# A change to a kernel

A Trainium2 kernel in raw Bass. Each change is traced through the code before it is run; then its result is given, and at the end why.

## The inputs

The reference program's inputs, by name, type and shape:

~~~text
x: float32 [100000, 64]
src: int32 [25000]
dst: int32 [25000]
edge_attr_2: float32 [25000, 2]
edge_weight: float32 [25000]
L0_gnn_W1: float32 [192, 64]
L0_gnn_b1: float32 [64]
L0_gnn_g1: float32 [64]
L0_gnn_be1: float32 [64]
L0_gnn_W2: float32 [64, 64]
L0_gnn_b2: float32 [64]
L0_gnn_g2: float32 [64]
L0_gnn_be2: float32 [64]
L0_gnn_W3: float32 [64, 64]
L0_gnn_b3: float32 [64]
L0_gnn_g3: float32 [64]
L0_gnn_be3: float32 [64]
L0_gnn_W4: float32 [64, 64]
L0_gnn_b4: float32 [64]
L0_gnn_g4: float32 [64]
L0_gnn_be4: float32 [64]
L1_gnn_Wf1: float32 [130, 64]
L1_gnn_bf1: float32 [64]
L1_gnn_Ws1: float32 [130, 64]
L1_gnn_bs1: float32 [64]
L1_gnn_gamma1: float32 [64]
L1_gnn_beta1: float32 [64]
L1_gnn_Wf2: float32 [130, 64]
L1_gnn_bf2: float32 [64]
L1_gnn_Ws2: float32 [130, 64]
L1_gnn_bs2: float32 [64]
L1_gnn_gamma2: float32 [64]
L1_gnn_beta2: float32 [64]
~~~

## The kernel

This version passes the check below. Parts that the changes do not touch are left out, as marked.

~~~python
import concourse.bass as bass
from concourse import mybir
from contextlib import ExitStack
F32 = mybir.dt.float32
BF16 = mybir.dt.bfloat16
I32 = mybir.dt.int32
ALU = mybir.AluOpType
ACT = mybir.ActivationFunctionType
AX = mybir.AxisListType
N, E, D = 100000, 25000, 64
P = 125
PN = 128
MAIN = N // PN * PN
NCOL = N // PN + 1
ECOL = E // P
GC = 8
W = GC * D
GT = 4
EG = ECOL // GT
Q = 4
BW = Q * W
BLK = 32
NB = (NCOL + BLK - 1) // BLK
LASTC = NCOL - BLK * (NB - 1)
STREAM = [(NB + 1) // 2, NB // 2]
TURNS = STREAM[0] + 1
FIRST_SPARE = N + PN
AHEAD = 25
UC = 16
UW = UC * D
NU = (NCOL + UC - 1) // UC
KA, KB = 112, P - 112
ZC = 26
ZR = 31 * ZC
NT = 128 * ZR
EPS = 1e-5
LAYERS = 4
STEPS = 2 * LAYERS
MAGIC = float(0x5F3759DF)
def wait(eng, sem, value):
    if isinstance(value, int) and value <= 0:
        return
    eng.wait_ge(sem, value)
def past(n, k):
    return not isinstance(n, int) or n >= k
def exists(j, u):
    return not isinstance(j, int) or 0 <= j < STREAM[u]
def unit(k, j):
    k, j = (k, j) if k >= 0 else (k + STEPS, j - 1)
    return (k % 2, k // 2, j) if exists(j, k % 2) else None
def landed(k, m):
    return 16 * k + 16 + (16 if isinstance(m, int) and m == NB - 1 else 0)
def final(j, u):
    return 32 if isinstance(j, int) and 2 * j + u == NB - 1 else 16
def nth(l, j, q):
    return Q * LAYERS * j + Q * l + q + 1
class Steps:
    def __init__(self, eng, sem):
        self.eng, self.sem, self.base, self.start, self.count, self.per, self.groups = eng, sem, 0, 0, 0, 0, 0
        self.last = None
    def begin(self, n):
        if self.groups == 1:
            self.per = self.count
        self.groups += 1
        written_out = isinstance(n, int) and isinstance(self.last, int)
        self.last = n
        if isinstance(n, int) and n == 0:
            self.start = self.base
        elif written_out:
            self.start = self.start + self.count
        else:
            self.start = n * self.per + self.base
        self.count = 0
    def phase(self):
        self.base = self.start + self.count
        self.start, self.count, self.groups = self.base, 0, 0
    def __call__(self, ins):
        self.count += 1
        ins.then_inc(self.sem, 1)
        self.eng.wait_ge(self.sem, self.start + self.count)
def by_pairs(eng, total, body, ahead=1, first=2):
    for g in range(first):
        body(g, g % 2)
    end = 2 * ((total - ahead) // 2)
    with eng.Fori(first // 2, end // 2) as h:
        body(2 * h, 0)
        body(2 * h + 1, 1)
    for g in range(end, total):
        body(g, g % 2)
def one_behind(eng, total, front, back):
    def body(g, parity):
        front(g, parity)
        if past(g, 1):
            back(g - 1, 1 - parity)
    by_pairs(eng, total, body, first=4)
    back(total - 1, (total - 1) % 2)
def gnn_kernel(nc, x, src, dst, attr, ew, mlp, conv, out, y_tab, x1_tab, agg_tab):
    ctx = ExitStack()
    with ctx:
        def sb(name, shape, dt=F32):
            return ctx.enter_context(nc.sbuf_tensor(name, shape, dt))
        def sem(name):
            return ctx.enter_context(nc.semaphore(name))
        def main(t):
            return t[0:MAIN, :].rearrange("(p c) d -> p (c d)", p=PN)
        ident = sb("ident", [128, 128])
        ones = sb("ones", [128, 128])
# ... lines 108 to 116 left out
        w_cen = sb("w_cen", [128, 5, D])
        w_blk = sb("w_blk", [128, LAYERS, 128])
        b_raw = sb("b_raw", [3, LAYERS, D])
        b_sum = sb("b_sum", [3, LAYERS])
        b_mean = sb("b_mean", [3, LAYERS])
        b_cen = sb("b_cen", [3, LAYERS, D])
        b_part = sb("b_part", [3, 3, LAYERS, D], BF16)
        b_rest = sb("b_rest", [3, 2, LAYERS, D])
        b_sel = sb("b_sel", [3, 3, LAYERS, D])
        b_row = sb("b_row", [3, LAYERS, GC, D], BF16)
        gain = sb("gain", [128, LAYERS])
        shift = sb("shift", [128, LAYERS])
        w_fs = sb("w_fs", [128, 2, 128])
        w_at = sb("w_at", [3 * GT, 2, GT * 128])
# ... lines 131 to 157 left out
        def carve(name, n, width):
            views[name] = [area[:, at[0] + k * width:at[0] + (k + 1) * width] for k in range(n)]
            at[0] += n * width
# ... lines 161 to 193 left out
        psum = [ctx.enter_context(nc.psum_tensor(f"bank{k}", [128, 512], F32)) for k in range(8)]
# ... lines 195 to 206 left out
        S = {name: sem(name) for name in names}
        block = ctx.enter_context(nc.Block())
        def halves(eng, dst_ap, src_ap, done):
            eng.dma_start(dst_ap[0:KA], src_ap[0:KA]).then_inc(done, 16)
            eng.dma_start(dst_ap[KA:P], src_ap[KA:P]).then_inc(done, 16)
        def block_parts(tab, tile, m):
            lanes = min(PN, tab.shape[0] - MAIN)
            if m < NB - 1:
                return [(main(tab)[:, m * BW:(m + 1) * BW], tile)]
            w = (LASTC - 1) * D
            return [(main(tab)[:, m * BW:m * BW + w], tile[:, 0:w]),
                    (tab[MAIN:MAIN + lanes, :], tile[0:lanes, w:w + D])]
        def unit_parts(tab, tile, m):
            if not isinstance(m, int) or m < NU - 1:
                return [(main(tab)[:, bass.ds(m * UW, UW)], tile)]
            w = (LASTC - 1) * D
            return [(main(tab)[:, m * UW:m * UW + w], tile[:, 0:w]), (tab[MAIN:MAIN + PN, :], tile[:, w:w + D])]
        def load_block(eng, tile, tab, m, done):
            for there, here in block_parts(tab, tile, m):
                eng.dma_start(here, there).then_inc(done, 16)
        def store_block(eng, tab, tile, m, done):
            for there, here in block_parts(tab, tile, m):
                eng.dma_start(there, here).then_inc(done, 16)
        def b8(ap):
            return ap.unsqueeze(2).to_broadcast([ap.shape[0], ap.shape[1], D])
        def cols(ap):
            return ap.rearrange("p (c d) -> p c d", d=D)
        N_ZERO = 16 * ZC
        SETUP_POOL = 5
        N_LOADS_W = 1 + LAYERS * 3
        N_LOADS_CONV = 2 * (2 * (1 + 2 * GT) + 2)
# ... lines 238 to 242 left out
        D_PE = 20
# ... lines 244 to 247 left out
        def _(sp):
# ... lines 249 to 252 left out
            def load_w(dst_ap, src_ap):
                sp.dma_start(dst_ap, src_ap).then_inc(S["loads_g"], 16)
# ... lines 255 to 260 left out
            def load_conv(dst_ap, src_ap):
                sp.dma_start(dst_ap, src_ap).then_inc(S["loads_conv"], 16)
            def load_convs(i):
                c = conv[i]
                for h, (wn, bn) in enumerate((("Wf", "bf"), ("Ws", "bs"))):
                    load_conv(w_fs[:, i, h * D:(h + 1) * D], c[wn][0:128, :])
                    for k in range(GT):
                        to = slice(k * 128 + h * D, k * 128 + (h + 1) * D)
                        load_conv(w_at[3 * k:3 * k + 2, i, to], c[wn][128:130, :])
                        load_conv(w_at[3 * k + 2:3 * k + 3, i, to], c[bn].unsqueeze(0))
                for k, name in enumerate(("gamma", "beta")):
                    load_conv(bn_gb[:, i, k, :], c[name].unsqueeze(0).to_broadcast([128, D]))
# ... lines 273 to 281 left out
            def clear(tab, k, done):
                v = tab.rearrange("(p c) d -> p (c d)", p=128)
                w = ZR // ZC * D
                sp.dma_start(v[:, k * w:(k + 1) * w], zeros).then_inc(done, 16)
            def load_z(j, u):
                if j:
                    sp.wait_ge(S[f"m_zn{u}"], nth(0, j - 1, Q - 1))
                else:
                    sp.wait_ge(S["a_scattered"], 32 * ECOL)
                load_block(sp, y_in[u], y_tab, 2 * j + u, S[f"m_y{u}"])
            def load_x(j, u):
                if j >= 2:
                    sp.wait_ge(S[f"m_stored{u}"], 16 * (j - 1))
                load_block(sp, x_in[j % 2][u], x, 2 * j + u, S[f"m_x{u}{j % 2}"])
# ... lines 296 to 320 left out
                    def load_unit(m):
                        for name, tab, tiles in (("r_x", x1_tab, r_x), ("r_a", agg_tab[0], r_a)):
                            for there, here in unit_parts(tab, tiles[m % 2], m):
                                sp.dma_start(here, there).then_inc(S[f"{name}{m % 2}"], 16)
# ... lines 325 to 334 left out
            def load_last(m):
                if m >= 4:
                    sp.wait_ge(S["f_out"], Q * (m - 3))
                for tab, tiles in ((x1_tab, l_x1), (y_tab, l_r), (agg_tab[1], l_a2)):
                    load_block(sp, tiles[m % 4], tab, m, S[f"f_in{m % 4}"])
# ... lines 340 to 347 left out
            for b in range(2):
                sp.wait_ge(S[f"f_stored{b}"], 16 * STREAM[b] + (16 if (NB - 1) % 2 == b else 0))
        @block.gpsimd
        def _(pool):
# ... lines 352 to 362 left out
            g.iota(spare_i[:, :, :].rearrange("p e (h k) -> p e h k", k=2), pattern=[[2 * P, 2], [0, GT // 2], [P, 2]], base=FIRST_SPARE, channel_multiplier=1)\
                .then_inc(S["iota_done"], 1)
            def waits(*pairs):
                for sem_, x in pairs:
                    wait(pool, sem_, x)
                pool.sem_inc(S["pool_passed"], 1)
            def gather(tab, b, e, k, done):
                g.indirect_dma_start(
                    out=rows[:, b, k, e, :], out_offset=None, in_=tab[0:N, :],
                    in_offset=bass.IndirectOffsetOnAxis(ap=g_idx[:, b, e, k:k + 1], axis=0),
                    compute_op=ALU.bypass).then_inc(done, 16)
            def scatter(tab, b, e, k, done):
                g.indirect_dma_start(
                    out=tab[:, :], out_offset=bass.IndirectOffsetOnAxis(ap=s_idx[:, b, e, k:k + 1], axis=0),
                    in_=vals[:, b, k, e, :], in_offset=None, compute_op=ALU.add).then_inc(done, 16)
            def a_gather(t, e):
                n, k = t // GT, t % GT
                if k == 0 and e == 0 and n >= 2:
                    pool.wait_ge(S[f"a_rows{n % 2}"], 128 * (n // 2))
                g.indirect_dma_start(
                    out=area[0:P, (2 * t + e) * D:(2 * t + e + 1) * D], out_offset=None, in_=x[0:N, :],
                    in_offset=bass.IndirectOffsetOnAxis(ap=end_i[:, e, t:t + 1], axis=0),
                    compute_op=ALU.bypass).then_inc(S[f"a_rows{n % 2}"], 16)
            def a_scatter(t, e):
                g.indirect_dma_start(
                    out=y_tab[:, :], out_offset=bass.IndirectOffsetOnAxis(ap=to_i[:, e, t:t + 1], axis=0),
                    in_=vals[:, t // GT % 2, t % GT, e, :], in_offset=None, compute_op=ALU.add)\
                    .then_inc(S["a_scattered"], 16)
            pool.wait_ge(S["loads_ends"], 64)
# ... lines 392 to 396 left out
            for t in range(ECOL):
                if t % GT == 0:
                    pool.wait_ge(S["a_sidx"], t // GT + 1)
                if t % 2 == 0:
                    waits((S["a_vals"], t // 2 + 1), (S["a_scattered"], 32 * t))
                for e in range(2):
                    a_scatter(t, e)
# ... lines 404 to 406 left out
                for t_, e in ahead[left:upto]:
                    a_gather(t_, e)
                left = max(left, min(upto, len(ahead)))
            assert left == len(ahead)
            step = Steps(pool, S["pool_step"])
            def inv_std(st, done):
                total, var, t, y = (st[:, k, :] for k in range(4))
                def scaled(o, i_, m, c):
                    return g.tensor_scalar(out=o, in0=i_, scalar1=m, scalar2=c, op0=ALU.mult, op1=ALU.add)
                def times(o, x_, y_):
                    return g.tensor_tensor(out=o, in0=x_, in1=y_, op=ALU.mult)
                def held(ins):
                    step(ins)
                    pool.sem_inc(S["pool_passed"], 1)
                held(scaled(var, total, 1.0 / D, EPS))
                step(scaled(y.bitcast(I32), var.bitcast(I32), -0.5, MAGIC))
                step(times(t, y, y))
                held(times(t, t, var))
                step(scaled(total, t, 0.375, -1.25))
                held(times(total, total, t))
                step(g.tensor_scalar(out=total, in0=total, scalar1=1.875, scalar2=1.0, op0=ALU.add, op1=ALU.mult))
                step(times(y, y, total))
                step(times(t, y, y))
                held(times(t, t, var))
                step(scaled(t, t, -0.5, 1.5))
                times(y, y, t).then_inc(done, 1)
            def m_turn(j, jp):
                step.begin(j)
                for k in range(STEPS):
                    if unit(k, j):
                        u, l, _ = unit(k, j)
                        waits((S[f"m_zss{u}"], nth(l, j, Q - 1)),)
                        inv_std(m_stat[:, u, :, :], S[f"m_rstd{u}"])
            by_pairs(pool, TURNS, m_turn, ahead=3)
            step.phase()
            for u in range(2):
                pool.wait_ge(S[f"m_stored{u}"], 16 * STREAM[u] + (16 if (NB - 1) % 2 == u else 0))
            for i in range(2):
                tab = x1_tab if i == 0 else agg_tab[0]
                def c_gathers(n, b, k, tab=tab):
                    for e in range(2):
                        gather(tab, b, e, k, S[f"c_rows{b}"])
                base = i * EG
                if i:
                    pool.wait_ge(S["c_xc"], base)
                    pool.wait_ge(S["c_scattered"], 16 * ECOL)
                for n in range(2):
                    pool.wait_ge(S["c_idx"], base + n + 1)
                    for k in range(GT):
                        c_gathers(n, n, k)
                pool.wait_ge(S["agg_clear"], N_ZERO * 2)
                def c_group(n, b, i=i, base=base, c_gathers=c_gathers):
                    more = not isinstance(n, int) or n + 2 < EG
                    if more:
                        waits((S["c_idx"], base + n + 3), (S["c_xc"], base + n + 1))
                    for k in range(GT):
                        if more:
                            c_gathers(n + 2, b, k)
                        if past(n, 1):
                            c_scatter(n - 1, 1 - b, k)
                def c_scatter(n, b, k, i=i, base=base):
                    if k == 0:
                        waits((S["c_sidx"], base + n + 1), (S["c_vals"], base + n + 1))
                    if k % 2 == 0:
                        waits((S["c_scattered"], 16 * (GT * (base + n) + k)),)
                    scatter(agg_tab[i], b, 0, k, S["c_scattered"])
                by_pairs(pool, EG, c_group)
                for k in range(GT):
                    c_scatter(EG - 1, (EG - 1) % 2, k)
        def newton(step, var, y, t):
            v = nc.vector
            step(v.tensor_scalar(out=y.bitcast(I32), in0=var.bitcast(I32), scalar1=-0.5, scalar2=MAGIC,
                                 op0=ALU.mult, op1=ALU.add))
            for _ in range(3):
                step(v.scalar_tensor_tensor(out=t, in0=y, scalar=-0.5, in1=y, op0=ALU.mult, op1=ALU.mult))
                step(v.tensor_tensor(out=t, in0=t, in1=var, op=ALU.mult))
                step(v.scalar_tensor_tensor(out=y, in0=t, scalar=1.5, in1=y, op0=ALU.add, op1=ALU.mult))
        def pair(rows_b):
            return rows_b.rearrange("p k e d -> p (k e) d")
        @block.vector
        def _(dve):
# ... lines 488 to 495 left out
            def p_front(m):
                dve.wait_ge(S[f"p_x{m % 3}"], landed(m // 3, m))
                step(v.tensor_reduce(out=f_stat[:, 0, :], in_=cols(pre_x[m % 3]), axis=AX.X, op=ALU.add))
                step(v.tensor_scalar(out=f_stat[:, 0, :], in0=f_stat[:, 0, :], scalar1=1.0 / D, scalar2=None,
                                     op0=ALU.mult))
                v.tensor_tensor(out=cols(pre_x[m % 3]), in0=cols(pre_x[m % 3]), in1=b8(f_stat[:, 0, :]),
                                op=ALU.subtract).then_inc(S["p_xc"], 1)
            def p_back(m):
                dve.wait_ge(S["p_sq"], m + 1)
                v.tensor_reduce(out=f_stat[:, 2, :], in_=cols(pre_sq), axis=AX.X, op=ALU.add)\
                    .then_inc(S["p_ss"], 1)
                dve.wait_ge(S["p_ss"], m + 1)
                step(v.tensor_scalar(out=f_stat[:, 3, :], in0=f_stat[:, 2, :], scalar1=1.0 / D, scalar2=EPS,
                                     op0=ALU.mult, op1=ALU.add))
                newton(step, f_stat[:, 3, :], f_stat[:, 4, :], f_stat[:, 5, :])
                for q in range(Q):
                    part = cols(pre_x[m % 3][:, q * W:(q + 1) * W])
                    v.scalar_tensor_tensor(out=part, in0=part, scalar=0.0, in1=b8(f_stat[:, 4, q * GC:(q + 1) * GC]),
                                           op0=ALU.max, op1=ALU.mult).then_inc(S["p_nrm"], 1)
            p_front(0)
            dve.wait_ge(S["loads_w"], 16 * N_LOADS_W)
            step(v.tensor_reduce(out=w_sum[:, :], in_=w_raw[:, :, :], axis=AX.X, op=ALU.add))
            step(v.tensor_scalar(out=w_mean[:, :], in0=w_sum[:, :], scalar1=1.0 / D, scalar2=None, op0=ALU.mult))
            step(v.tensor_tensor(out=w_cen[:, :, :], in0=w_raw[:, :, :], in1=b8(w_mean[:, :]), op=ALU.subtract))
            dve.wait_ge(S["w_zero"], 3)
            step(v.tensor_copy(w_blk[0:D, :, 0:D], w_cen[0:D, 1:5, :]))
            step(v.tensor_copy(w_blk[D:128, :, D:128], w_cen[D:128, 1:5, :]))
            step(v.tensor_reduce(out=b_sum[:, :], in_=b_raw[:, :, :], axis=AX.X, op=ALU.add))
            step(v.tensor_scalar(out=b_mean[:, :], in0=b_sum[:, :], scalar1=1.0 / D, scalar2=None, op0=ALU.mult))
            step(v.tensor_tensor(out=b_cen[:, :, :], in0=b_raw[:, :, :], in1=b8(b_mean[:, :]), op=ALU.subtract))
            step(v.tensor_copy(b_part[:, 0], b_cen[:, :, :]))
# ... lines 527 to 529 left out
            step(v.tensor_copy(b_part[:, 2], b_rest[:, 1]))
            step(v.tensor_scalar(out=b_sel[:, 0], in0=b_part[:, 0], scalar1=ident[0:3, 0:1], scalar2=None,
                                 op0=ALU.mult))
            for k in (1, 2):
                step(v.scalar_tensor_tensor(out=b_sel[:, k], in0=b_part[:, k], scalar=ident[0:3, k:k + 1],
                                            in1=b_sel[:, k - 1], op0=ALU.mult, op1=ALU.add))
            for l in range(LAYERS):
                step(v.tensor_copy(b_row[:, l], b_sel[:, 2, l].unsqueeze(1).to_broadcast([3, GC, D])))
            v.tensor_copy(b_sum[0:1, 0:1], b_mean[0:1, 0:1]).then_inc(S["w_ready"], 1)
# ... lines 539 to 550 left out
            def a_group(n, b):
# ... lines 552 to 555 left out
                step(v.tensor_reduce(out=st[:, 0, :], in_=ends, axis=AX.X, op=ALU.add))
                step(v.tensor_scalar(out=st[:, 1, :], in0=st[:, 0, :], scalar1=1.0 / D, scalar2=None,
                                     op0=ALU.mult))
                v.tensor_tensor(out=cols(xc[:, b]), in0=ends, in1=b8(st[:, 1, :]),
# ... lines 560 to 579 left out
                        newton(step, st[:, 3, :], st[:, 4, :], st[:, 5, :])
                        step(v.tensor_tensor(out=st[:, 6, :].rearrange("p (k e) -> p k e", e=2),
                                             in0=st[:, 4, :].rearrange("p (k e) -> p k e", e=2),
                                             in1=ew_s[:, bass.ds(GT * n, GT)].unsqueeze(2)
                                             .to_broadcast([P, GT, 2]), op=ALU.mult))
                        wait(dve, S["a_t"], 2 * (n - 1))
                        v.scalar_tensor_tensor(out=pair(hw[:, b]), in0=cols(xc[:, b]), scalar=0.0,
                                               in1=b8(st[:, 6, :]), op0=ALU.max, op1=ALU.mult)\
                            .then_inc(S["a_hw"], 1)
                tmp = r_tmp[:, b]
                step(v.tensor_tensor(out=tmp[:, 0], in0=spare[:, :, :], in1=e_key[:, b], op=ALU.subtract))
                step(v.scalar_tensor_tensor(out=tmp[:, 1], in0=repeat[:, b], scalar=1.0, in1=tmp[:, 0],
                                            op0=ALU.min, op1=ALU.mult))
                v.tensor_tensor(out=to_i[:, :, bass.ds(GT * n, GT)], in0=tmp[:, 1], in1=e_key[:, b], op=ALU.add)\
                    .then_inc(S["a_sidx"], 1)
            by_pairs(dve, EG, a_group)
            step.phase()
            def reduce_sq(u, l, j, q):
                dve.wait_ge(S[f"m_zsq{u}"], nth(l, j, q))
                v.tensor_reduce(out=m_stat[:, u, 0, q * GC:(q + 1) * GC], in_=cols(z_sq[u][:, q * W:(q + 1) * W]),
                                axis=AX.X, op=ALU.add).then_inc(S[f"m_zss{u}"], 1)
            def scale(u, l, j, q):
                dve.wait_ge(S[f"m_rstd{u}"], LAYERS * j + l + 1)
                wait(dve, S[f"m_zt{u}"], nth(l, j, q) - Q)
                z = y_in[u][:, q * W:(q + 1) * W] if l == 0 else psum[4 * u + q][:, :]
                v.tensor_tensor(out=cols(z_nrm[u][:, q * W:(q + 1) * W]), in0=cols(z),
                                in1=b8(m_stat[:, u, 3, q * GC:(q + 1) * GC]), op=ALU.mult)\
                    .then_inc(S[f"m_zn{u}"], 1)
            def m_turn(j, jp):
                for k in range(STEPS):
                    u, l = k % 2, k // 2
                    if l == 0 and exists(j - 1, u):
                        for q in range(Q):
                            c = slice(q * W, (q + 1) * W)
                            dve.wait_ge(S[f"m_back{u}"], Q * (j - 1) + q + 1)
                            if q == 0:
                                dve.wait_ge(S[f"m_x{u}{1 - jp}"], 8 * j + 8 * jp - 16 + final(j - 1, u))
                            v.tensor_tensor(out=x_in[1 - jp][u][:, c], in0=psum[4 * u + q][:, :],
                                            in1=x_in[1 - jp][u][:, c], op=ALU.add).then_inc(S[f"m_out{u}"], 1)
                    this, before = unit(k, j), unit(k - 1, j)
                    for q in range(Q):
                        if this:
                            reduce_sq(*this, q)
                        if before:
                            scale(*before, q)
            by_pairs(dve, TURNS, m_turn, ahead=3)
            step.phase()
            def offset_row(i):
                row_step.begin(i)
                offs = bn_s[0:3, i, 1, :]
                part, rest, sel = t_part[:, :, i], t_rest[:, :, i], t_sel[:, :, i]
                row_step(v.tensor_copy(part[:, 0], offs))
                row_step(v.tensor_tensor(out=rest[:, 0], in0=offs, in1=part[:, 0], op=ALU.subtract))
                row_step(v.tensor_copy(part[:, 1], rest[:, 0]))
                row_step(v.tensor_tensor(out=rest[:, 1], in0=rest[:, 0], in1=part[:, 1], op=ALU.subtract))
                row_step(v.tensor_copy(part[:, 2], rest[:, 1]))
                row_step(v.tensor_scalar(out=sel[:, 0], in0=part[:, 0], scalar1=ident[0:3, 0:1], scalar2=None,
                                         op0=ALU.mult))
                for k in (1, 2):
                    row_step(v.scalar_tensor_tensor(out=sel[:, k], in0=part[:, k], scalar=ident[0:3, k:k + 1],
                                                    in1=sel[:, k - 1], op0=ALU.mult, op1=ALU.add))
                v.tensor_copy(t_row[:, i], sel[:, 2].unsqueeze(1).to_broadcast([3, GC, D])).then_inc(S["r_row"], 1)
            def f_result(m):
                for q in range(Q):
                    c = slice(q * W, (q + 1) * W)
                    dve.wait_ge(S["f_sum"], Q * m + q + 1)
                    if m >= 2:
                        dve.wait_ge(S[f"f_stored{m % 2}"], 16 * (m // 2))
                    v.scalar_tensor_tensor(out=blk[m % 2][:, c], in0=psum[4 * (m % 2) + q][:, :], scalar=0.0,
                                           in1=l_x1[m % 4][:, c], op0=ALU.max, op1=ALU.add).then_inc(S["f_out"], 1)
            for i in range(2):
# ... lines 651 to 653 left out
                def c_front(n, b, i=i, base=base):
# ... lines 655 to 658 left out
                    if i == 0:
                        step(v.tensor_reduce(out=st[:, 0, :], in_=pair(rows[:, b]), axis=AX.X, op=ALU.add))
                        step(v.tensor_scalar(out=st[:, 1, :], in0=st[:, 0, :], scalar1=1.0 / D, scalar2=None,
                                             op0=ALU.mult))
                        v.tensor_tensor(out=cols(xc[:, b]), in0=pair(rows[:, b]), in1=b8(st[:, 1, :]),
                                        op=ALU.subtract).then_inc(S["c_xc"], 1)
                    else:
                        v.tensor_tensor(out=cols(xc[:, b]), in0=pair(rows[:, b]),
                                        in1=bn_s[0:P, 0, 0, :].unsqueeze(1).to_broadcast([P, GC, D]),
# ... lines 668 to 676 left out
                    if i == 0:
# ... lines 678 to 684 left out
                        v.scalar_tensor_tensor(out=pair(hw[:, b]), in0=cols(xc[:, b]), scalar=0.0,
                                               in1=b8(st[:, 4, :]), op0=ALU.max, op1=ALU.mult)\
                            .then_inc(S["c_hw"], 1)
                    else:
                        dve.wait_ge(S["c_xc"], c + 1)
                        step(v.tensor_tensor(out=sq[:, b], in0=xc[:, b],
# ... lines 691 to 695 left out
                def c_back(n, b, base=base):
# ... lines 697 to 699 left out
                    z = psum[4 + b][0:P, :].rearrange("p (k w) -> p k w", w=128)
                    back(v.tensor_scalar(out=dve_e[:, 0], in0=act_e[:, 0], scalar1=1.0, scalar2=None,
                                         op0=ALU.add))
                    back(v.reciprocal(out=dve_e[:, 1], in_=dve_e[:, 0]))
# ... lines 704 to 731 left out
                def c_back_and_unit(n, b, c_back=c_back):
                    c_back(n, b)
                    if not isinstance(n, int) or n < NU:
                        if isinstance(n, int) and n == 0:
                            offset_row(0)
                        r_front(n, b)
# ... lines 738 to 762 left out
                step(v.tensor_tensor(out=bn_w[:, 4:6, :], in0=sums[:, :, 0, :], in1=sums[:, :, 1, :], op=ALU.add))
                step(v.tensor_scalar(out=bn_w[:, 4:6, :], in0=bn_w[:, 4:6, :], scalar1=1.0 / N, scalar2=None,
                                     op0=ALU.mult))
                step(v.tensor_tensor(out=bn_w[:, 6, :], in0=bn_w[:, 5, :], in1=bn_w[:, 5, :], op=ALU.mult))
# ... lines 767 to 777 left out
            for m in range(NB):
                dve.wait_ge(S[f"f_in{m % 4}"], 48 * (m // 4 + 1) + (48 if m == NB - 1 else 0))
                v.tensor_tensor(out=cols(l_a2[m % 4]), in0=cols(l_a2[m % 4]),
                                in1=bn_s[:, 1, 0, :].unsqueeze(1).to_broadcast([128, BLK, D]),
# ... lines 782 to 786 left out
        def _(act):
            a = nc.scalar
            step = Steps(act, S["act_step"])
            def load(dst_ap, src_ap):
                act.dma_start(dst_ap, src_ap).then_inc(S["loads_w"], 16)
                n_loads[0] += 1
            n_loads = [0]
            for l in range(LAYERS):
                w = mlp["W1"][128:192, :] if l == 0 else mlp[f"W{l + 1}"]
                for h in range(2):
                    load(w_raw[h * D:(h + 1) * D, 1 + l, :], w)
# ... lines 798 to 800 left out
            def copy(o, i_):
                return a.activation(o, i_, ACT.Copy)
            def group_of(table, n):
                return table[:, :, bass.ds(GT * n, GT)]
            def p_squares(m):
                act.wait_ge(S["p_xc"], m + 1)
                wait(act, S["p_ss"], m)
                a.activation(pre_sq, pre_x[m % 3], ACT.Square).then_inc(S["p_sq"], 1)
            def p_evict_t(m, q):
                act.wait_ge(S["p_xt"], Q * m + q + 1)
                wait(act, S["p_z"], Q * (m - 1) + q + 1)
                copy(pre_ht[:, q * W:(q + 1) * W], psum[q][:, :]).then_inc(S["p_ht"], 1)
            def p_evict_z(m, q):
                act.wait_ge(S["p_z"], Q * m + q + 1)
                wait(act, S["p_stored"], 16 * m)
                copy(pre_z[:, q * W:(q + 1) * W], psum[4 + q][:, :]).then_inc(S["p_ze"], 1)
# ... lines 817 to 826 left out
            act.wait_ge(S["p_ss"], NB)
            copy(e_key[:, 0], group_of(end_f, 0)).then_inc(S["key_ready"], 1)
            def a_group(n, b):
                act.wait_ge(S["a_xc"], n + 1)
                a.activation(sq[:, b], xc[:, b], ACT.Square).then_inc(S["a_sq"], 1)
                def keep_sums(h):
                    w = 2 * n + h
                    act.wait_ge(S["a_t"], w + 1)
                    wait(act, S["a_v"], w - 1)
                    copy(s_t[:, h, :], psum[2 + h][:, 0:4 * P]).then_inc(S["a_ts"], 1)
                def keep_values(h):
                    w = 2 * n + h
                    act.wait_ge(S["a_v"], w + 1)
                    wait(act, S["a_scattered"], 64 * (w - 3))
                    copy(vals[:, b, 2 * h:2 * h + 2].rearrange("p k e d -> p e k d"),
                         psum[4 + h][0:P, 0:4 * D].rearrange("p (e k d) -> p e k d", e=2, k=2))\
                        .then_inc(S["a_vals"], 1)
                keep_sums(0)
                if not isinstance(n, int) or n + 1 < EG:
                    wait(act, S["a_sidx"], n)
                    copy(e_key[:, 1 - b], group_of(end_f, n + 1)).then_inc(S["key_ready"], 1)
                keep_sums(1)
                keep_values(0)
                keep_values(1)
            by_pairs(act, EG, a_group, ahead=3)
            act.wait_ge(S["loads_g"], 16 * 4 * LAYERS)
            def m_turn(j, jp):
                for k in range(STEPS):
                    this, before = unit(k, j), unit(k - 1, j)
                    if this:
                        u, l, _ = this
                        for q in range(Q):
                            if l:
                                act.wait_ge(S[f"m_z{u}"], (LAYERS - 1) * Q * j + Q * (l - 1) + q + 1)
                                z = psum[4 * u + q][:, :]
                            else:
                                act.wait_ge(S[f"m_y{u}"], 16 * j + final(j, u))
                                z = y_in[u][:, q * W:(q + 1) * W]
                            wait(act, S[f"m_zss{u}"], nth(l, j, q) - Q)
                            a.activation(z_sq[u][:, q * W:(q + 1) * W], z, ACT.Square)\
                                .then_inc(S[f"m_zsq{u}"], 1)
                    if before:
                        u, l, jb = before
                        for q in range(Q):
                            act.wait_ge(S[f"m_zt{u}"], nth(l, jb, q))
                            a.activation(h_t[u][:, q * W:(q + 1) * W], psum[4 * u + q][:, :], ACT.Tanh,
                                         bias=shift[:, l:l + 1], scale=gain[:, l:l + 1]).then_inc(S[f"m_h{u}"], 1)
            by_pairs(act, TURNS, m_turn, ahead=3)
            for i in range(2):
                base = i * EG
                if i:
                    act.wait_ge(S["c_rows1"], EG * 64)
                    act.wait_ge(S["c_rows0"], EG * 64)
                for n in range(2):
                    copy(g_idx[:, n], group_of(end_i, n)).then_inc(S["c_idx"], 1)
                def c_slots(n, b, base=base):
                    c = n + base
                    wait(act, S["c_same"], c - 1)
                    copy(e_key[:, b], group_of(end_f, n)).then_inc(S["c_slots"], 1)
                    wait(act, S["c_att"], c - 1)
                    copy(e_at[:, b, :, 0:2], at_s[:, bass.ds(GT * n, GT), :]).then_inc(S["c_slots"], 1)
                c_slots(0, 0)
                act.wait_ge(S["c_rows0"], i * EG * 64 + 128)
                copy(g_idx[:, 0], group_of(end_i, 2)).then_inc(S["c_idx"], 1)
                def c_body(n, b, i=i, base=base, c_slots=c_slots):
                    c = n + base
                    if i == 0:
                        act.wait_ge(S["c_xc"], c + 1)
                        a.activation(sq[:, b], xc[:, b], ACT.Square).then_inc(S["c_sq"], 1)
                    act.wait_ge(S["c_att"], c + 1)
                    copy(at_t[:, b, :], psum[6][0:3 * GT, 384:384 + P]).then_inc(S["c_atc"], 1)
                    if not isinstance(n, int) or n + 1 < EG:
                        c_slots(n + 1, 1 - b)
                    if past(n, 1):
# ... lines 901 to 903 left out
                    a.activation(zt[:, 0:Q * P], psum[2][:, 0:Q * P], ACT.Relu).then_inc(S["c_zt"], 1)
                    if i and past(n, 1) and (not isinstance(n, int) or n - 1 < NU):
                        r_squares(n - 1, 1 - b)
                    if i == 0:
                        act.wait_ge(S["c_hw"], c + 1)
                        copy(h_keep[0:P, bass.ds(n * W, W)], hw[:, b].rearrange("p k e d -> p (k e d)"))\
                            .then_inc(S["c_keep"], 1)
                    if not isinstance(n, int) or n + 3 < EG:
                        act.wait_ge(S[f"c_rows{1 - b}"], i * EG * 64 + (n + b) * 64 + 128)
                        copy(g_idx[:, 1 - b], group_of(end_i, n + 3)).then_inc(S["c_idx"], 1)
                    if past(n, 1):
                        c_results(n - 1, 1 - b)
                    if i and past(n, 2):
                        r_results(n - 2, b)
                def r_squares(m, b):
                    act.wait_ge(S["r_xc"], m + 1)
                    wait(act, S["r_ss"], m)
                    a.activation(r_sq, r_x[b], ACT.Square).then_inc(S["r_sq"], 1)
                def r_results(m, b):
                    for q in range(2):
                        act.wait_ge(S["r_sum"], 2 * m + q + 1)
                        wait(act, S["r_stored"], 16 * m)
                        a.activation(r_o[:, q * W:(q + 1) * W], psum[1 + 2 * q][:, :], ACT.Relu)\
                            .then_inc(S["r_out"], 1)
                def c_messages(n, b, base=base):
                    c = n + base
                    step.begin(n)
                    act.wait_ge(S["c_z"], c + 1)
                    wait(act, S["c_msg"], c)
                    z = psum[4 + b][0:P, :].rearrange("p (k w) -> p k w", w=128)
                    step(a.activation(act_e[:, 1], z[:, :, D:], ACT.Abs))
                    step(a.activation(act_e[:, 2], act_e[:, 1], ACT.Exp, scale=-1.0))
                    a.activation(act_e[:, 3], act_e[:, 2], ACT.Ln, bias=ones[0:P, 0:1])
                    a.activation(act_e[:, 0], z[:, :, 0:D], ACT.Exp, scale=-1.0).then_inc(S["c_act"], 1)
                def c_results(n, b, base=base):
                    c = n + base
                    wait(act, S["c_scattered"], 16 * GT * (c - 1))
                    copy(s_idx[:, b, 0], to_i[:, 0, bass.ds(GT * n, GT)]).then_inc(S["c_sidx"], 1)
                    act.wait_ge(S["c_v"], GT * (c + 1))
                    copy(vals[:, b, :, 0, :], psum[6][0:P, 0:GT * D].rearrange("p (k d) -> p k d", d=D))\
                        .then_inc(S["c_vals"], 1)
                by_pairs(act, EG, c_body, ahead=3, first=4)
                c_messages(EG - 1, (EG - 1) % 2)
                c_results(EG - 1, (EG - 1) % 2)
# ... lines 948 to 957 left out
        def _(pe):
# ... lines 959 to 962 left out
            def key_row(b, e, k, bank, at_c):
                return t_.matmul(bank[0:P, at_c:at_c + P], e_key[:, b, e, k:k + 1].to_broadcast([P, P]), idp,
                                 start=True, stop=True)
            def a_keys(n, b, h):
                wait(pe, S["a_same"], 2 * n + h - 1)
                for c in range(4):
                    last = key_row(b, c // 2, 2 * h + c % 2, psum[h], c * P)
                last.then_inc(S["a_r"], 1)
            def four(bank, source, q):
                for a in range(Q):
                    last = t_.transpose(bank[:, a * 128:(a + 1) * 128],
                                        source[:, q * W + a * 128:q * W + (a + 1) * 128], ident[:, :])
                return last
            def layer(bank, source, l, q):
                t_.matmul(bank[:, :], ones3[:, :], b_row[:, l].rearrange("p c d -> p (c d)"), start=True, stop=False)
                for a in range(Q):
                    last = t_.matmul(bank[:, a * 128:(a + 1) * 128],
                                     source[:, q * W + a * 128:q * W + (a + 1) * 128], w_blk[:, l, :],
                                     start=False, stop=(a == Q - 1))
                return last
            for m in range(NB):
                for q in range(Q + 1):
# ... lines 985 to 995 left out
            def a_group(n, b):
                a_keys(n, b, 1)
                pe.wait_ge(S["a_hw"], n + 1)
                def target_sums(h):
                    w = 2 * n + h
                    pe.wait_ge(S["a_same"], w + 1)
                    wait(pe, S["a_ts"], w - 1)
                    for e in range(2):
                        for k in range(2):
                            last = t_.matmul(psum[2 + h][e * D:(e + 1) * D, 0:4 * P], hw[:, b, 2 * h + k, 1 - e, :],
                                             a_same[h][:, 2 * e + k, :], start=k == 0, stop=k == 1)
                    last.then_inc(S["a_t"], 1)
                def times_w1(h):
                    w = 2 * n + h
                    pe.wait_ge(S["a_ts"], w + 1)
                    wait(pe, S["a_vals"], w - 1)
                    for c in range(4):
                        last = t_.matmul(psum[4 + h][0:P, c * D:(c + 1) * D], s_t[:, h, c * P:(c + 1) * P],
                                         w_cen[:, 0, :], start=True, stop=True)
                    last.then_inc(S["a_v"], 1)
                target_sums(0)
                target_sums(1)
                times_w1(0)
                if not isinstance(n, int) or n + 1 < EG:
                    pe.wait_ge(S["key_ready"], n + 2)
                    a_keys(n + 1, 1 - b, 0)
                times_w1(1)
            by_pairs(pe, EG, a_group)
            pe.wait_ge(S["a_scattered"], 32 * ECOL)
            def m_turn(j, jp):
                for k in range(STEPS):
                    u, l = k % 2, k // 2
                    bank = psum[4 * u:4 * u + 4]
                    if l == 0 and exists(j - 1, u):
                        for q in range(Q):
                            pe.wait_ge(S[f"m_h{u}"], nth(LAYERS - 1, j - 1, q))
                            four(bank[q], h_t[u], q).then_inc(S[f"m_back{u}"], 1)
                    if l and exists(j, u):
                        for q in range(Q):
                            pe.wait_ge(S[f"m_h{u}"], nth(l - 1, j, q))
                            layer(bank[q], h_t[u], l, q).then_inc(S[f"m_z{u}"], 1)
                    before = unit(k - 1, j)
                    if before:
                        ub, lb, jb = before
                        for q in range(Q):
                            pe.wait_ge(S[f"m_zn{ub}"], nth(lb, jb, q))
                            if lb == 0 and past(jb, 1):
                                pe.wait_ge(S[f"m_out{ub}"], Q * (jb - 1) + q + 1)
                            four(psum[4 * ub + q], z_nrm[ub], q).then_inc(S[f"m_zt{ub}"], 1)
            by_pairs(pe, TURNS, m_turn, ahead=3)
            for i in range(2):
                base = i * EG
                if i == 0:
                    pe.wait_ge(S["loads_conv"], 16 * N_LOADS_CONV)
                    for u in range(2):
                        pe.wait_ge(S[f"m_out{u}"], STREAM[u] * Q)
                else:
                    pe.wait_ge(S["bn_done"], 1)
                def c_keys(n, b, base=base):
                    wait(pe, S["c_same"], n + base)
                    for k in range(GT):
                        last = key_row(b, 0, k, psum[0], k * P)
                    last.then_inc(S["c_r"], 1)
                pe.wait_ge(S["c_slots"], 2 * base + 2)
                c_keys(0, 0)
                def r_sums(m, b, q):
                    bank, part = psum[1 + 2 * q], slice(q * W, (q + 1) * W)
                    if q == 0:
                        pe.wait_ge(S["r_row"], 1)
                        pe.wait_ge(S["r_p"], m + 1)
                        pe.wait_ge(S["r_h"], m + 1)
                    wait(pe, S["r_out"], 2 * (m - 1) + q + 1 if past(m, 1) else 0)
                    t_.matmul(bank[:, :], ones3[:, :], t_row[:, 0].rearrange("p c d -> p (c d)"),
                              start=True, stop=False)
                    t_.matmul(bank[:, :], ident[:, :], r_a[b][:, part], start=False, stop=False)
                    t_.matmul(bank[:, :], ident[:, :], r_x[b][:, part], start=False, stop=True)\
                        .then_inc(S["r_sum"], 1)
                def c_front(n, b, i=i, base=base, c_keys=c_keys):
# ... lines 1074 to 1080 left out
                    for k in range(GT):
                        last = t_.transpose(psum[2][:, k * P:(k + 1) * P],
                                            hw[:, b, k].rearrange("p e d -> p (e d)"), idp)
                    last.then_inc(S["c_ht"], 1)
                    if i and past(n, 2):
                        r_sums(n - 2, b, 0)
                    pe.wait_ge(S["c_atc"], c + 1)
# ... lines 1088 to 1090 left out
                    for k in range(GT):
                        last = t_.matmul(psum[4 + b][0:P, k * 128:(k + 1) * 128], zt[:, k * P:(k + 1) * P],
                                         w_fs[:, i, :], start=False, stop=(k == GT - 1))
                    last.then_inc(S["c_z"], 1)
                    if i and past(n, 2):
                        r_sums(n - 2, b, 1)
                    if not isinstance(n, int) or n + 1 < EG:
                        pe.wait_ge(S["c_slots"], 2 * c + 4)
                        c_keys(n + 1, 1 - b)
                def c_back(n, b, base=base):
# ... lines 1101 to 1103 left out
                    for h in range(2):
                        t_.matmul(psum[7][:, 0:1], flat[:, h * 128:(h + 1) * 128], ones[0:P, 0:1],
                                  start=not past(n, 1) and h == 0,
                                  stop=isinstance(n, int) and n == EG - 1 and h == 1)
                    wait(pe, S["c_vals"], c)
                    pe.wait_ge(S["c_same"], c + 1)
                    for k in range(GT):
                        for j in range(2):
                            last = t_.matmul(psum[6][0:P, k * D:(k + 1) * D],
                                             same[:, b, k // 2 * 2 + j, k % 2 * P:(k % 2 + 1) * P],
                                             msg[:, b, k // 2 * 2 + j, :], start=j == 0, stop=j == 1)
                        last.then_inc(S["c_v"], 1)
                one_behind(pe, EG, c_front, c_back)
                pe.wait_ge(S["c_same"], EG * (i + 1))
# ... lines 1118 to 1122 left out
                for m in range(NB):
                    pe.wait_ge(S[f"d_in{m % 4}"], d_loads[i][m])
                    pairs = (D_PE if m < NB - 1 else LASTC) // 2
                    for j in range(pairs):
                        pair_ = d_slot[m % 4][:, j * 128:(j + 1) * 128]
                        last = t_.matmul(psum[0][:, 0:128], pair_, pair_, start=m == 0 and j == 0,
                                         stop=m == NB - 1 and j == pairs - 1)
                    last.then_inc(S["d_used"], 1)
                pe.wait_ge(S["bn_ready"], 2 * (i + 1))
                pe.wait_ge(S["d_red"], i + 1)
                t_.matmul(psum[1][:, 0:128], ones[:, :], bn_x[:, 0], start=True, stop=False)
                t_.matmul(psum[1][:, 0:D], ones[:, :], bn_w[:, 9, :], start=False, stop=True)
                last = t_.matmul(psum[1][:, 128:256], ones[:, :], bn_x[:, 1], start=True, stop=True)
                last.then_inc(S["bn_sum"], 1)
            pe.wait_ge(S["r_row"], 2)
            for m in range(NB):
                pe.wait_ge(S[f"f_in{m % 4}"], 48 * (m // 4 + 1) + (48 if m == NB - 1 else 0))
                for q in range(Q):
                    bank, part = psum[4 * (m % 2) + q], slice(q * W, (q + 1) * W)
# ... lines 1142 to 1148 left out
_MLP = [f"{n}{l}" for l in range(1, 5) for n in ("W", "b", "g", "be")]
_CONV = ["Wf", "bf", "Ws", "bs", "gamma", "beta"]
def kernel(**inputs):
# ... lines 1152 to 1156 left out
    for name, value in inputs.items():
        a = np.ascontiguousarray(value)
        arrays[f"in_{name}"] = a
        aps[name] = nc.dram_tensor(f"in_{name}", a.shape, mybir.dt.from_np(a.dtype), kind="ExternalInput").ap()
    out = nc.dram_tensor("out", (N, D), F32, kind="ExternalOutput").ap()
    tables = [nc.dram_tensor(name, (NT, D), F32).ap() for name in ("y_tab", "x1_tab", "agg1_tab", "agg2_tab")]
# ... lines 1163 to 1169 left out
~~~

## The check

Each version is built for the chip and then run in the instruction-level simulator with its race detector on. The run must end, and the outputs must be finite and agree with the reference within bounds. A version can fail by a data race, a semaphore race, a deadlock, NaN or inf, wrong values, a read of memory that it has not written, or a refusal by the build. The simulator fills memory that was never written with NaN and refuses most reads of bytes that still belong to an earlier tile.

## Change 1, to the kernel above

~~~diff
--- before.py
+++ after.py
@@ -45,9 +45,15 @@
     return not isinstance(n, int) or n >= k
 def exists(j, u):
     return not isinstance(j, int) or 0 <= j < STREAM[u]
+def due(k, j):
+    k, j = (k, j) if k >= 0 else (k + STEPS, j - 1)
+    l = k // 2
+    if k % 2 == 0:
+        return 0, l, j
+    return 1, (l + 2) % LAYERS, j - 1 if l < 2 else j
 def unit(k, j):
-    k, j = (k, j) if k >= 0 else (k + STEPS, j - 1)
-    return (k % 2, k // 2, j) if exists(j, k % 2) else None
+    u, l, jb = due(k, j)
+    return (u, l, jb) if exists(jb, u) else None
 def landed(k, m):
     return 16 * k + 16 + (16 if isinstance(m, int) and m == NB - 1 else 0)
 def final(j, u):
@@ -56,24 +62,23 @@
     return Q * LAYERS * j + Q * l + q + 1
 class Steps:
     def __init__(self, eng, sem):
-        self.eng, self.sem, self.base, self.start, self.count, self.per, self.groups = eng, sem, 0, 0, 0, 0, 0
-        self.last = None
+        self.eng, self.sem, self.base, self.start, self.count = eng, sem, 0, 0, 0
+        self.last, self.loop = None, None
     def begin(self, n):
-        if self.groups == 1:
-            self.per = self.count
-        self.groups += 1
-        written_out = isinstance(n, int) and isinstance(self.last, int)
-        self.last = n
         if isinstance(n, int) and n == 0:
-            self.start = self.base
-        elif written_out:
+            self.start, self.loop = self.base, None
+        elif isinstance(n, int) and isinstance(self.last, int):
             self.start = self.start + self.count
         else:
-            self.start = n * self.per + self.base
+            if self.loop is None:
+                self.loop = self.last + 1, self.start + self.count, self.count
+            first, start, per = self.loop
+            self.start = (n - first) * per + start
+        self.last = n
         self.count = 0
     def phase(self):
         self.base = self.start + self.count
-        self.start, self.count, self.groups = self.base, 0, 0
+        self.start, self.count = self.base, 0
     def __call__(self, ins):
         self.count += 1
         ins.then_inc(self.sem, 1)
@@ -607,7 +612,7 @@
                     .then_inc(S[f"m_zn{u}"], 1)
             def m_turn(j, jp):
                 for k in range(STEPS):
-                    u, l = k % 2, k // 2
+                    u, l, _ = due(k, j)
                     if l == 0 and exists(j - 1, u):
                         for q in range(Q):
                             c = slice(q * W, (q + 1) * W)
@@ -854,15 +859,15 @@
                 for k in range(STEPS):
                     this, before = unit(k, j), unit(k - 1, j)
                     if this:
-                        u, l, _ = this
+                        u, l, jb = this
                         for q in range(Q):
                             if l:
-                                act.wait_ge(S[f"m_z{u}"], (LAYERS - 1) * Q * j + Q * (l - 1) + q + 1)
+                                act.wait_ge(S[f"m_z{u}"], (LAYERS - 1) * Q * jb + Q * (l - 1) + q + 1)
                                 z = psum[4 * u + q][:, :]
                             else:
-                                act.wait_ge(S[f"m_y{u}"], 16 * j + final(j, u))
+                                act.wait_ge(S[f"m_y{u}"], 16 * jb + final(jb, u))
                                 z = y_in[u][:, q * W:(q + 1) * W]
-                            wait(act, S[f"m_zss{u}"], nth(l, j, q) - Q)
+                            wait(act, S[f"m_zss{u}"], nth(l, jb, q) - Q)
                             a.activation(z_sq[u][:, q * W:(q + 1) * W], z, ACT.Square)\
                                 .then_inc(S[f"m_zsq{u}"], 1)
                     if before:
@@ -1024,15 +1029,15 @@
             pe.wait_ge(S["a_scattered"], 32 * ECOL)
             def m_turn(j, jp):
                 for k in range(STEPS):
-                    u, l = k % 2, k // 2
+                    u, l, jb = due(k, j)
                     bank = psum[4 * u:4 * u + 4]
                     if l == 0 and exists(j - 1, u):
                         for q in range(Q):
                             pe.wait_ge(S[f"m_h{u}"], nth(LAYERS - 1, j - 1, q))
                             four(bank[q], h_t[u], q).then_inc(S[f"m_back{u}"], 1)
-                    if l and exists(j, u):
+                    if l and exists(jb, u):
                         for q in range(Q):
-                            pe.wait_ge(S[f"m_h{u}"], nth(l - 1, j, q))
+                            pe.wait_ge(S[f"m_h{u}"], nth(l - 1, jb, q))
                             layer(bank[q], h_t[u], l, q).then_inc(S[f"m_z{u}"], 1)
                     before = unit(k - 1, j)
                     if before:
~~~

### Trace

1. The diff, hunk by hunk.
- Hunk 1 adds `due(k, j)` and rewrites `unit` on top of it. Stream 1 (odd k) is rotated by two layers: k=1,3 now mean layers 2,3 of block j-1, and k=5,7 mean layers 0,1 of block j.
- Hunk 2 rewrites `Steps.begin` and `phase`, which every `Steps` semaphore count uses.
- Hunk 3, vector `m_turn`: `u, l, _ = due(k, j)`. This moves the stream 1 residual add (`m_back1`, `m_x1*`, `m_out1`, banks 4 to 7).
- Hunk 4, scalar `m_turn`: the waits on `m_z`, `m_y` and `m_zss` use `jb`.
- Hunk 5, tensor `m_turn`: `due`, `exists(jb, u)`, and `m_h` with `jb`.
- No hunk falls in the gpsimd block, although its `m_turn` calls `unit`.

2. Constants. NCOL = 782, NB = 25, STREAM = [13, 12], TURNS = 14. `by_pairs(..., ahead=3)` runs turns 0 and 1 written out, 2 to 9 in the loop (end = 2*(11//2) = 10), and 10 to 13 written out.

3. Does `due` cover every unit once? For stream 1, turn 0 has k=1,3 with block -1, so `exists` gives None, and k=5,7 give layers 0,1 of block 0. Turn 1 has k=1 (2, block 0), k=3 (3, block 0), k=5 (0, block 1), k=7 (1, block 1). Turn 12 has layers 2,3 of block 11, while k=5,7 name block 12, which does not exist. The residual add of block 11 comes at turn 12, k=5, through `exists(j - 1, u)`. Turn 13 only does the stream 0 add of block 12. For k=-1, `due` yields k=7 of turn j-1, layer 1 of block j-1. Coverage is complete and in order per stream.

4. Does `Steps` still count rightly? `inv_std` has 11 stepped instructions and a twelfth that increments `done`. Turn 0 has 6 units (k = 0,2,4,5,6,7), so 66; turn 1 has 8, so 88. At the first symbolic turn `self.loop = (2, 66 + 88 = 154, 88)` and the start is (n-2)*88 + 154, which is right for turn 2. At n=10 with a symbolic `last`, the same formula gives 858, equal to 154 + 8*88. Turns 11 to 13 add counts directly. For the uniform users (such as `c_messages`, last = 2 and first symbolic 3) the result equals n*per + base. `begin(0)` clears the old loop. The arithmetic closes on these lines.

5. Scalar engine. At turn 1, k=1, `this` = (1, 2, 0). The wait is `m_z1` >= 12*0 + 4*1 + q + 1 = 5..8. The tensor engine produces those at k=1 by `layer(bank[q], h_t[1], 2, q)` after `m_h1` >= nth(1, 0, q) = 5..8, which the tanh at turn 1, k=0 (`before` = (1,1,0)) supplies. The `m_zss1` wait is nth(2,0,q) - 4 = 5..8, supplied by layer 1's reductions. These agree with `jb`.

6. Vector engine, residual add at k=5. `m_back1` comes from the tensor engine at k=5 after `m_h1` nth(3, j-1, q), whose tanh is at k=4. The layer 0 transpose of stream 1 at k=6 waits `m_out1` >= Q*(jb-1)+q+1, incremented at k=5. The banks stay ordered within the stream.

7. Gpsimd `m_turn`, the unedited user. It reads:
`u, l, _ = unit(k, j)`
`waits((S[f"m_zss{u}"], nth(l, j, Q - 1)),)`
`inv_std(m_stat[:, u, :, :], S[f"m_rstd{u}"])`
The block index returned by `unit` is thrown away and the turn number j is used. Before the change the two were equal. Are they still? For even k and for k=5,7, yes. For k=1,3 the unit belongs to block j-1, so the wait asks 16 more than it should.

8. Turn 0 by hand. k=5: wait `m_zss1` >= nth(0,0,3) = 4, then `m_rstd1` = 1. k=7: wait >= nth(1,0,3) = 8, then `m_rstd1` = 2. Both are met, since `reduce_sq` raises `m_zss1` by 4 at each of k=5 and k=7.

9. Turn 1, k=0: stream 0, layer 0, block 1, wait `m_zss0` >= 16+4 = 20, which is met. k=1: `unit(1, 1)` = (1, 2, 0), wait `m_zss1` >= nth(2, 1, 3) = 16 + 8 + 3 + 1 = 28. The vector engine at turn 1, k=1 issues `reduce_sq(1, 2, 0, q)` four times, bringing `m_zss1` from 8 to 12.

10. Can anything bring it to 28? The vector engine goes on to k=2: `reduce_sq(0, 1, 1, 0)`, then `scale(1, 2, 0, 0)`, whose first line is `dve.wait_ge(S["m_rstd1"], LAYERS * 0 + 2 + 1 = 3)`. `m_rstd1` is 2, and only gpsimd's `inv_std` raises it. Gpsimd is held at `m_zss1` >= 28. The remaining 16 increments of `m_zss1` are later reductions (layer 3 of block 0, layers 0 to 2 of block 1) on the vector engine, which is an in-order queue held at this wait. Each waits for the other with no schedule escaping it.

11. Might the reduction of k=2 itself be stuck earlier? It needs `m_zsq0` from the scalar engine, which needs `m_z0` from the tensor engine at k=2 and tanh of layer 0, block 1. Those follow from turn 1, k=0 and k=1 work that does not need `m_rstd1` = 3. Either way, 28 is not reached.

12. Sync queue. Its loop order is partly left out. `load_z(1, 1)` waits `m_zn1` >= nth(0, 0, 3) = 4, met at turn 0, k=6. The sync queue does not raise `m_rstd1` or `m_zss1`, so no ordering there could free the cycle.

13. Does something else fail earlier? Up to turn 1, k=1 the gpsimd waits are correct and the `m_stat` and bank accesses follow their semaphores. The excessive wait is stricter, so it opens no race. New Python names are defined and integer expressions such as `(n - first) * per + start` are plain arithmetic on a loop value, as `n * per + base` was. No operand or shape changes. No build fault shows.

14. Weighing. The rotation and the counters are consistent on vector, scalar and tensor engines, but gpsimd still waits with the turn number for stream 1's layers 2 and 3. At turn 1, k=1 gpsimd wants `m_zss1` = 28 with 12 available, while vector wants `m_rstd1` = 3 with 2 available. This is certain on every schedule, and the forecast is that the run stops there without end.

Verdict before the run: it deadlocks (chance of passing: 2 in 100).

### Result

The version deadlocked.

~~~text
DeadlockException: Deadlock detected!
simulate(): machine quiescent with 46 timeline(s) still parked — deadlock:
  core 0 I-11701: parked on SemWait { wait: SyncWait { sync_type: semaphore, id: 157, ant_name: Some("m_zt1"), wait_mode: sem_ge_imm, wait_value: Some(9), wait_reg: None }, receive_overhead_ns: 8 }
  core 0 I-15563: parked on SemWait { wait: SyncWait { sync_type: semaphore, id: 155, ant_name: Some("m_zn1"), wait_mode: sem_ge_imm, wait_value: Some(9), wait_reg: None }, receive_overhead_ns: 29 }
[cut]
~~~

## Trying a fix

Step 10 found this fault. The printed waits, `m_zt1` >= 9 (scalar) and `m_zn1` >= 9 (tensor), are nth(2, 0, 0), behind its held `scale(1, 2, 0, 0)`; the gpsimd and vector lines are cut. The gpsimd wait must use the block that `unit` returns.

~~~diff
--- before.py
+++ after.py
@@ -440,6 +440,6 @@
                 for k in range(STEPS):
                     if unit(k, j):
-                        u, l, _ = unit(k, j)
-                        waits((S[f"m_zss{u}"], nth(l, j, Q - 1)),)
+                        u, l, jb = unit(k, j)
+                        waits((S[f"m_zss{u}"], nth(l, jb, Q - 1)),)
                         inv_std(m_stat[:, u, :, :], S[f"m_rstd{u}"])
             by_pairs(pool, TURNS, m_turn, ahead=3)
~~~

At turn 1, k=1 the gpsimd wait becomes `m_zss1` >= 12, which the four reductions just issued supply, so `m_rstd1` reaches 3 and the scaling goes on. Even k and k=5,7 keep their values, and the number of steps is unchanged. The remaining risk is the left-out store order on the sync queue and the left-out users of `Steps`; the printed waits fit the rotation, so a pass is likely. Chance of passing: 88 in 100.

The patched version passed the check.

The patched version passed, so the wait was the fault, and its end shows no second one behind it; it was not run on a chip. The patch cures the fault: the wait asks for the sums of its own unit, with no order added and the rotation kept whole. The forecast named the left-out sync order and the left-out users of `Steps` only as risks. Hunk 2 was not tested alone.

## Why change 1 failed

The deciding rule comes from the code: a wait that no reachable increment can meet never ends. Before the change, `unit` returned the turn number itself for every k from 0 up, so gpsimd lost nothing by discarding the block index and counting with `j`. The rotation ended that equality for stream 1's layers 2 and 3. A chip would hang likewise (not run).

The trace in hindsight. The forecast was right. Steps 9 and 10 decided it, and their counts hold, as do 66, 154 and 858 in step 4. Step 4 leaned on left-out lines for where `c_messages` is called, and step 12 on a sync loop partly left out; neither carried the verdict. The risks named for `Steps` and for the left-out sync order did not show in the check: the patched version leaves both alone and passes.

To carry over. When a helper starts returning a shifted block index, check every caller on every engine, and especially one that discards that index and computes a semaphore value from the turn number.
